# A change to a kernel

A Trainium2 kernel in Tile. Each change is traced through the code before it is run; then its result is given, and at the end why.

## The inputs

The reference program's inputs, by name, type and shape:

~~~text
L0_attn_x: float32 [4, 512, 128]
L0_attn_w_down_q: float32 [64, 128]
L0_attn_w_down_kv: float32 [64, 128]
L0_attn_w_up_q: float32 [1024, 64]
L0_attn_w_up_k: float32 [1024, 64]
L0_attn_w_up_v: float32 [1024, 64]
L0_attn_w_out: float32 [128, 1024]
L0_attn_ln_scale: float32 [128]
L0_attn_ln_bias: float32 [128]
L0_ffn_gate_w: float32 [8, 128]
L0_ffn_gate_b: float32 [8]
L0_ffn_w1: float32 [8, 128, 512]
L0_ffn_b1: float32 [8, 512]
L0_ffn_w3: float32 [8, 128, 512]
L0_ffn_b3: float32 [8, 512]
L0_ffn_w2: float32 [8, 256, 128]
L0_ffn_b2: float32 [8, 128]
L0_ffn_sw1: float32 [128, 512]
L0_ffn_sb1: float32 [512]
L0_ffn_sw3: float32 [128, 512]
L0_ffn_sb3: float32 [512]
L0_ffn_sw2: float32 [256, 128]
L0_ffn_sb2: float32 [128]
L1_attn_Wq: float32 [128, 128]
L1_attn_bq: float32 [128]
L1_attn_Wk: float32 [128, 128]
L1_attn_bk: float32 [128]
L1_attn_Wv: float32 [128, 128]
L1_attn_bv: float32 [128]
L1_attn_Wo: float32 [128, 128]
L1_attn_bo: float32 [128]
L1_attn_beta: float32 [16]
L1_ffn_router_w: float32 [8, 128]
L1_ffn_lora_down: float32 [8, 16, 128]
L1_ffn_lora_up: float32 [8, 128, 16]
L2_attn_W_q: float32 [128, 128]
L2_attn_b_q: float32 [128]
L2_attn_W_k: float32 [128, 128]
L2_attn_b_k: float32 [128]
L2_attn_W_v: float32 [128, 128]
L2_attn_b_v: float32 [128]
L2_attn_W_o: float32 [128, 128]
L2_attn_b_o: float32 [128]
L2_ffn_Wg: float32 [128, 8]
L2_ffn_W1: float32 [8, 128, 512]
L2_ffn_W2: float32 [8, 512, 128]
L3_attn_Wq: float32 [128, 128]
L3_attn_bq: float32 [128]
L3_attn_Wk: float32 [128, 128]
L3_attn_bk: float32 [128]
L3_attn_Wv: float32 [128, 128]
L3_attn_bv: float32 [128]
L3_attn_Wo: float32 [128, 128]
L3_attn_bo: float32 [128]
L3_ffn_W_r: float32 [128, 128]
L3_ffn_W_k: float32 [128, 128]
L3_ffn_W_v: float32 [128, 128]
L3_ffn_mu_r: float32 [128]
L3_ffn_mu_k: float32 [128]
~~~

## The kernel

This version passes the check below. Parts that the changes do not touch are left out, as marked.

~~~python
import math
from contextlib import ExitStack
from types import SimpleNamespace
import numpy as np
import concourse.bass as bass
import concourse.tile as tile
from concourse import mybir
from concourse._compat import with_exitstack
F32 = mybir.dt.float32
AF = mybir.ActivationFunctionType
ALU = mybir.AluOpType
AX = mybir.AxisListType
PSUM = bass.MemoryType.PSUM
P = 128
B, S, D = 4, 512, 128
NT = S // P
EPS = 1e-5
NE = 8
# ... lines 19 to 24 left out
CAP = S // NE
HID = 512
ROOM = B * S + P
def done(b):
    return (b + 1) * 2 * S // P + NE - 1
NTL = done(B - 1)
NEG = -1.0e30
WHOLE = 1.5 * 2.0**23
def shape_constants():
# ... lines 34 to 42 left out
    c["iota"] = np.broadcast_to(np.arange(NE * CAP), (P, NE * CAP))
    c["slot0"] = np.broadcast_to(CAP * np.arange(NE), (P, NE))
    c["slot01"] = np.broadcast_to((2 * CAP * np.arange(NE)[None] + CAP * np.arange(2)[:, None]).ravel(), (P, 2 * NE))
# ... lines 46 to 50 left out
    c["first"] = np.broadcast_to(NE - e, (P, NE))
# ... lines 52 to 93 left out
def laid_out(i):
# ... lines 95 to 98 left out
    w13 = [both(k).reshape(n, D, L0_I, 2).transpose(1, 0, 3, 2) for k in ("w1", "w3")]
# ... lines 100 to 105 left out
    a["w2"] = both("w2").reshape(n, 2, P, D).transpose(2, 0, 1, 3)
# ... lines 107 to 118 left out
        up.append(np.stack([w.T, swapped.T], axis=1))
# ... lines 120 to 167 left out
def tile_macaron(ctx: ExitStack, tc: tile.TileContext, a: dict, out: bass.AP):
# ... lines 169 to 174 left out
    nc.vector.tensor_reduce(top, worst, AX.X, ALU.max)
# ... lines 176 to 179 left out
    bad = look.tile([1, 1], mybir.dt.int32, tag="bad", name="bad")
# ... lines 181 to 188 left out
def program(ctx: ExitStack, tc: tile.TileContext, a: dict, out: bass.AP, worst):
# ... lines 190 to 205 left out
    def load(pool, key, shape=None, rows=None, later=None):
        src = a[key]
        shape = list(src.shape) if shape is None else shape
        t = pool.tile(shape, F32, tag="w_" + key, name="w_" + key)
# ... lines 210 to 262 left out
    def ranks(v, n):
# ... lines 264 to 272 left out
        nc.vector.tensor_reduce(rank, gt, AX.X, ALU.add)
# ... lines 274 to 281 left out
    def exps(logits, n):
        mx = tiny.tile([P, n], F32, tag="mx", name="mx")
        nc.vector.tensor_reduce(mx, logits, AX.X, ALU.max)
# ... lines 285 to 288 left out
    def to_shares(ex, n):
        sm = tiny.tile([P, n], F32, tag="sm", name="sm")
        nc.vector.tensor_reduce(sm, ex, AX.X, ALU.add)
# ... lines 292 to 301 left out
    def expert(w, work, b, e, xnT, comb):
# ... lines 303 to 309 left out
                t1 = work.tile([P, S], F32, tag="t1", name="t1", bufs=3)
# ... lines 311 to 322 left out
        for t in range(NT):
            for c in range(2):
                nc.tensor.matmul(po[:, t * P : (t + 1) * P], lhsT=h[:, c, t * P : (t + 1) * P], rhs=w["w2"][:, e, c, :], start=(c == 0), stop=(c == 1))
# ... lines 326 to 349 left out
    def by_expert(w, rooms, key):
        sorted_x, sorted_y = rooms
        I32 = mybir.dt.int32
# ... lines 353 to 356 left out
        rows = kept([P, B, 2, NT], "rows")
# ... lines 358 to 365 left out
        sent = []
        group = f"rows{key}"
        def apart(k):
            k = k.ins
            if sent:
                tc.declare_no_dep(k, group=group, reason="rows of their own")
            tc.add_to_no_dep_group(group, k)
            sent.append(k)
        def route(b, work, rows_pool=None, slow=False):
# ... lines 375 to 413 left out
            at = work.tile([P, NT, NE], F32, tag="at", name="at")
# ... lines 415 to 418 left out
            nc.vector.tensor_reduce(rows[:, b], mine, AX.X, ALU.add)
# ... lines 420 to 422 left out
            def weigh():
# ... lines 424 to 427 left out
                nc.vector.tensor_reduce(share[:, b], part, AX.X, ALU.add)
# ... lines 429 to 458 left out
        def common(b, work):
# ... lines 460 to 466 left out
                    t1 = work.tile([P, S], F32, tag="t1", name="t1", bufs=3)
# ... lines 468 to 481 left out
            for t in range(NT):
                for c in range(2):
                    nc.tensor.matmul(po[:, t * P : (t + 1) * P], lhsT=h[:, c, t * P : (t + 1) * P], rhs=w["w2"][:, NE, c, :], start=(c == 0), stop=(c == 1))
# ... lines 485 to 495 left out
        def plan(work):
# ... lines 497 to 501 left out
            for e in range(NE):
                r = nc.values_load(ibase[0:1, e : e + 1], engines=(ENG.SP,), min_val=0, max_val=ROOM * NE - P, skip_runtime_bounds_check_because="an expert's end")
# ... lines 504 to 515 left out
            first = work.tile([P, B, NE], F32, tag="first", name="first")
            nc.vector.tensor_reduce(first, low, AX.X, ALU.add)
            ahead = work.tile([P, B], F32, tag="ahead", name="ahead")
            nc.vector.tensor_reduce(ahead, made[:, :B, :], AX.X, ALU.add)
            nc.vector.tensor_tensor(first, first, ahead.unsqueeze(2).to_broadcast([P, B, NE]), ALU.add)
            lead = work.tile([P, B * NE], F32, tag="lead", name="lead")
            by = lead.rearrange("p (b e) -> p b e", b=B)
            nc.vector.tensor_tensor(by, made[:, :B, :], first, ALU.subtract)
            nc.vector.scalar_tensor_tensor(by, by, float(P), w["c_room"].unsqueeze(1).to_broadcast([P, B, NE]), ALU.mult, ALU.add)
            nc.vector.tensor_tensor(run, first, run, ALU.add)
# ... lines 526 to 534 left out
            nc.vector.tensor_reduce(who, steps, AX.X, ALU.add)
# ... lines 536 to 545 left out
            def places():
# ... lines 547 to 555 left out
                for b in range(B):
                    at = []
                    for k, table in enumerate((start, own, other)):
# ... lines 559 to 561 left out
                        nc.vector.tensor_reduce(v, mine, AX.X, ALU.add)
# ... lines 563 to 571 left out
        def tiles(work, iwho, later=()):
# ... lines 573 to 575 left out
            def fetch(u):
                xs = work.tile([P, 2, D], F32, tag="xs", name="xs", bufs=5)
                for k, i in enumerate(units[u]):
                    r = nc.values_load(iwho[0:1, 1, i : i + 1], engines=(ENG.SP,), min_val=0, max_val=ROOM * NE - P, skip_runtime_bounds_check_because="a tile's row")
                    got = nc.sync.dma_start(out=xs[:, k, :], in_=sorted_x[bass.ds(r, P), :]).ins
                    for s in sent:
# ... lines 582 to 604 left out
                nc.vector.tensor_tensor(v[:, :n], pa[:, :n, :], st[u]["t1"][:, :n], ALU.mult)
# ... lines 606 to 614 left out
            def down(u, part):
# ... lines 616 to 626 left out
                for k in range(n):
                    for c in range(2):
                        nc.tensor.matmul(py[:, k * P : (k + 1) * P], lhsT=st[u]["hT"][:, (2 * k + c) * P : (2 * k + c + 1) * P], rhs=w["w2"][:, bass.ds(st[u]["e"][k], 1), c].rearrange("p o d -> p (o d)"), start=(c == 0), stop=(c == 1))
                y = work.tile([P, 2, D], F32, tag="ys", name="ys", bufs=3)
# ... lines 631 to 661 left out
        def back(b, work, late=3):
# ... lines 663 to 666 left out
            for t in range(NT):
                for j in range(2):
                    y = work.tile([P, D], F32, tag="yg", name="yg", bufs=5)
                    nc.gpsimd.indirect_dma_start(out=y, out_offset=None, in_=sorted_y[: done(b) * P, :], in_offset=bass.IndirectOffsetOnAxis(ap=ito[:, b, j, t : t + 1], axis=0), bounds_check=done(b) * P - 1, oob_is_err=False)
                    got.append((t, j, y))
                    if len(got) > late:
# ... lines 673 to 678 left out
    def chain(*parts):
        for p in parts:
            yield from p
# ... lines 682 to 693 left out
    def l0_attn(w, work):
# ... lines 695 to 697 left out
        NP = L0_H // 2
# ... lines 699 to 702 left out
        def begin(b):
# ... lines 704 to 720 left out
            U = work.tile([P, NP, S], F32, tag="U", name="U")
# ... lines 722 to 725 left out
        def prepare(hp, cT):
# ... lines 727 to 737 left out
            for n, _ in heads_of(hp):
                nm = tiny.tile([P, NT], F32, tag="nm", name="nm", bufs=2)
                for t2 in range(NT // 2):
# ... lines 741 to 744 left out
                    nc.vector.tensor_reduce(nm[:, 2 * t2 : 2 * t2 + 2], sc, AX.X, ALU.max, negate=True)
# ... lines 746 to 754 left out
        late = []
        def attend(hp, V, U, sums):
            for n, h in heads_of(hp):
# ... lines 758 to 765 left out
                if late:
                    late.pop()()
# ... lines 768 to 777 left out
                late.append(values)
        def end(b, U, sums):
            late.pop()()
# ... lines 781 to 791 left out
        made = {0: begin(0)}
        in_turns(prepare(0, made[0][0]))
        for n, (b, hp) in enumerate(todo):
            ahead = []
            if n + 1 < len(todo):
                b1, hp1 = todo[n + 1]
                if hp1 == 0:
                    made[b1] = begin(b1)
                ahead = [prepare(hp1, made[b1][0])]
            in_turns(attend(hp, *made[b][1:]), *ahead)
            if hp == NP - 1:
                end(b, *made[b][2:])
# ... lines 804 to 853 left out
    def l0_attn_quick(w, work, head, made, first, early, late):
# ... lines 855 to 857 left out
        NP = L0_H // 2
# ... lines 859 to 875 left out
        def end(b, U, sums):
# ... lines 877 to 904 left out
        raw, qk = first
        ends, begins, side = [], [], iter(())
# ... lines 907 to 915 left out
        for n, (b, hp) in enumerate(todo):
# ... lines 917 to 922 left out
            for half in range(2):
                pTs.append(work.tile([P, 2, 2, S], F32, tag="pT", name="pT", bufs=3))
                for t in (2 * half, 2 * half + 1):
                    if t == NT - 1 and n + 1 < len(todo):
                        if n + 2 < len(todo):
                            b1, hp1 = todo[n + 2]
                            if hp1 == 0:
                                finish(chain(*begins))
# ... lines 931 to 933 left out
            if advance(ends):
                side = late(b - 1)
# ... lines 936 to 944 left out
            if advance(ends):
                side = late(b - 1)
            else:
                aside(2)
            if hp == NP - 1:
                finish(side)
                ends.append(end(b, U, sums))
# ... lines 952 to 957 left out
        finish(chain(*ends))
        return late(B - 1)
    deep = [4]
    def normed_parts(b, work, got, engine=nc.vector, bufs=None):
# ... lines 962 to 979 left out
    def lora(b, w, work):
# ... lines 981 to 994 left out
        gate = tiny.tile([P, 1], F32, tag="gate1", name="gate1", bufs=4)
        nc.vector.tensor_reduce(gate, ex[:, 0, :], AX.X, ALU.add)
# ... lines 997 to 1000 left out
        nc.scalar.activation(dT, pd, AF.Identity, scale=gate)
# ... lines 1002 to 1017 left out
    held = []
    def l1_attn(s, w, work, qkv):
# ... lines 1020 to 1038 left out
        else:
# ... lines 1040 to 1042 left out
            def add_up(m):
                nc.vector.tensor_reduce(scf[:, :, m], prs[m].rearrange("p t (h d) -> p (t h) d", d=DH), AX.X, ALU.add)
# ... lines 1045 to 1053 left out
            nc.vector.tensor_reduce(mx, scf, AX.X, ALU.max)
# ... lines 1055 to 1061 left out
            nc.vector.tensor_reduce(sm, scf, AX.X, ALU.add)
# ... lines 1063 to 1083 left out
    def l1_row(b, w, work, qkv):
        return chain(lora(b, w, work), l1_attn(b, w, work, qkv), lora(b, w, work))
    def padded_attn(n, w, work, causal):
# ... lines 1087 to 1097 left out
        def begin(b):
# ... lines 1099 to 1112 left out
        def prepare(g, xnT, got):
# ... lines 1114 to 1121 left out
            for t in range(NT):
# ... lines 1123 to 1130 left out
                for j2 in range(NJ // 2):
                    nc.vector.tensor_reduce(nm[:, t, 2 * j2 : 2 * j2 + 2, DH], sc[j2][:, :, :cols], AX.X, ALU.max, negate=True)
# ... lines 1133 to 1139 left out
        late = []
        def attend(b, g, U, qa, kT):
            pTs = [work.tile([P, 2, NT, S], F32, tag="pT", name="pT", bufs=2) for _ in range(NJ // 2)]
            for t in range(NT):
# ... lines 1144 to 1154 left out
                if t == 0 and late:
                    late.pop()()
# ... lines 1157 to 1164 left out
            late.append(values)
        def end(b, U):
            late.pop()()
# ... lines 1168 to 1182 left out
        made, ready = {0: begin(0)}, []
        in_turns(prepare(0, made[0][0], ready))
        for n, (b, g) in enumerate(todo):
            ahead, got = [], []
            if n + 1 < len(todo):
                b1, g1 = todo[n + 1]
                if g1 == 0:
                    made[b1] = begin(b1)
                ahead = [prepare(g1, made[b1][0], got)]
            in_turns(attend(b, g, made[b][1], *ready), *ahead)
            if g == NG - 1:
                end(b, made[b][1])
            ready = got
    def heads_at_once(rows, w, work, tasks, w3, late):
# ... lines 1197 to 1206 left out
        def begin(k):
# ... lines 1208 to 1268 left out
        def end(k):
# ... lines 1270 to 1282 left out
        def end_all(k):
# ... lines 1284 to 1288 left out
            xn = late().tile([P, NT, D], F32, tag="xns", name="xns", bufs=2)
            xnT = keep.tile([P, S], F32, tag=f"xnT{b}", name=f"xnT{b}")
            mixed = [late().tile([P, S], F32, tag=f"t{m}", name=f"t{m}") for m in range(2)]
            kT = late().tile([P, S], F32, tag="kT3", name="kT3")
# ... lines 1293 to 1322 left out
            for i in range(2):
                lo = max(cols[i].start, 1)
                for m in (1, 0):
                    t0 = mixed[m]
                    nc.vector.tensor_scalar(t0[:, lo : cols[i].stop], xnT[:, lo - 1 : cols[i].stop - 1], w3["nmu"][:, m : m + 1], None, ALU.mult)
                    nc.vector.scalar_tensor_tensor(t0[:, cols[i]], xnT[:, cols[i]], w3["l3_mu"][:, m : m + 1], t0[:, cols[i]], ALU.mult, ALU.add)
            xr, xk = mixed
            halves = []
            rr = late().tile([P, S], F32, tag="r3", name="r3")
            for i in range(2):
                pkr = big()
                nc.tensor.matmul(pkr[:, 0, :N], lhsT=w3["l3_wk"], rhs=xk[:, cols[i]], start=True, stop=True)
                for j, t in enumerate(tiles[i]):
                    nc.tensor.matmul(pkr[:, 1, j * P : (j + 1) * P], lhsT=xr[:, t * P : (t + 1) * P], rhs=w3["l3_wr"], start=True, stop=True)
# ... lines 1337 to 1342 left out
            for i in range(2):
                pv = spare()
                for j, t in enumerate(tiles[i]):
                    nc.tensor.matmul(pv[:, j * P : (j + 1) * P], lhsT=kT[:, t * P : (t + 1) * P], rhs=w3["l3_wv"], start=True, stop=True)
# ... lines 1347 to 1363 left out
        def add_stream(name, unit, after=(), ready=0.0, first=False):
            s = SimpleNamespace(name=name, unit=unit, after=set(after), ready=ready)
            streams.insert(0 if first else len(streams), s)
        def through_with(name, ready):
            for o in streams:
                if name in o.after:
                    o.after.discard(name)
# ... lines 1371 to 1383 left out
        def side(room):
            while room > 0:
                s = next((s for s in streams if not s.after and s.ready <= now[0]), None)
# ... lines 1387 to 1389 left out
        for name, unit, after in tasks:
            if name.startswith("begin"):
                k = int(name[5:])
                unit = begin(k)
                after = list(after) + ([f"end{k - 2}"] if k > 1 else []) + ([f"begin{k - 1}"] if k else [])
            add_stream(name, unit, after)
            if name.startswith("begin") and k < len(rows) - 1:
                add_stream(f"end{k}", end(k), [f"turn{k}.{NG - 1}"])
        todo = [(k, *s) for k in range(len(rows)) for s in steps_of(k)]
        pTs, waiting, po = {}, [], []
        i = 0
        def values():
            n = waiting.pop(0)
            k, g, parts, ends = todo[n]
# ... lines 1404 to 1407 left out
            if ends:
                U = work.tile([P, S], F32, tag="U", name="U", bufs=3)
# ... lines 1410 to 1414 left out
        while i < len(todo) or waiting or streams:
            going = i < len(todo) and todo[i][0] in made
            if going:
                busy[0] = True
                k, g, parts, ends = todo[i]
# ... lines 1420 to 1433 left out
            elif not going:
                busy[0] = False
                able = [s for s in streams if not s.after]
                s = next((s for s in able if s.ready <= now[0]), None)
                if s is None:
                    s = min(able, key=lambda s: s.ready)
# ... lines 1440 to 1449 left out
    def l2_gates(sh, m, n, gt):
        pick = tiny.tile([P, n, NE], F32, tag="pick", name="pick", bufs=1)
        nc.vector.scalar_tensor_tensor(pick, sh, 0.5, m, ALU.mult, ALU.mult)
        nc.vector.tensor_reduce(gt, pick, AX.X, ALU.add)
# ... lines 1454 to 1461 left out
        nc.tensor.matmul(before, lhsT=w["c_before"], rhs=m, start=True, stop=False)
        nc.tensor.matmul(before[:, 1:, :], lhsT=w["c_ones"], rhs=sofar, start=False, stop=True)
    def l2_slots(before, m, n, first, none):
        pos = tiny.tile([P, n, NE], F32, tag="pos", name="pos", bufs=1)
        nc.vector.tensor_tensor(pos, before, m, ALU.mult)
        place = tiny.tile([P, n], F32, tag="place", name="place", bufs=2)
        nc.vector.tensor_reduce(place, pos, AX.X, ALU.add)
        slot = tiny.tile([P, n], F32, tag="slot", name="slot", bufs=2)
        k = first.shape[1]
        split = lambda v: v.rearrange("p (i t) e -> p i t e", i=k)
        at = tiny.tile([P, n, NE], F32, tag="at2", name="at2", bufs=1)
        nc.vector.tensor_tensor(split(at), split(m), first.unsqueeze(2).to_broadcast([P, k, n // k, NE]), ALU.mult)
        nc.vector.tensor_reduce(slot, at, AX.X, ALU.add)
        nc.vector.tensor_tensor(slot, slot, place, ALU.add)
        nc.vector.tensor_scalar(place, place, float(CAP), float(none), ALU.is_ge, ALU.mult)
        nc.vector.tensor_tensor(slot, slot, place, ALU.add)
        return slot
    def l2_ffn(w, work, rows):
        routes, rest = l2_parts(w, work, rows)
        return chain(together(*routes) if len(rows) == 2 else chain(*routes), rest)
    def l2_parts(w, work, rows):
        NP = NE // 2
        NH = HID // P
        nr = len(rows)
        Xe = work.tile([P, NE, nr, CAP], F32, tag="Xe", name="Xe")
        gates = [work.tile([P, NT], F32, tag=f"gate{i}", name=f"gate{i}") for i in range(nr)]
        sent = [work.tile([P, NP, S], F32, tag=f"sent{i}", name=f"sent{i}") for i in range(nr)]
        def route(i, b):
            got = []
            yield from normed_parts(b, work, got, nc.scalar, 2)
            xn, xnT = got
            lg = tiny.tile([P, NT, NE], F32, tag="lg", name="lg", bufs=2)
            l2_shares(xnT, w, lg)
            sh = exps(lg, NT)
            yield
            to_shares(sh, NT)
            m = chosen(sh, NT, 1)
            l2_gates(sh, m, NT, gates[i])
            pp = one()
            before = pp[:, : NT * NE].rearrange("p (t e) -> p t e", t=NT)
            l2_counts(before, m, l2_sofar(m, 1)[:, 0], w)
            slot = l2_slots(before, m, NT, w["c_slot0"].unsqueeze(1), 2 * NE * CAP)
            px = one()
            ds = []
            for t in range(NT):
                d = work.tile([P, NE * CAP], F32, tag="disp", name="disp", bufs=8)
                nc.vector.tensor_scalar(d, w["c_iota"], slot[:, t : t + 1], None, ALU.is_equal)
                nc.tensor.matmul(px, lhsT=xn[:, t, :], rhs=d, start=(t == 0), stop=(t == NT - 1))
                ds.append(d)
            nc.scalar.copy(Xe[:, :, i, :], px.rearrange("p (e c) -> p e c", e=NE))
            for q in range(NP):
                pt = one()
                for t in range(NT):
                    nc.tensor.transpose(pt[:, t * P : (t + 1) * P], ds[t][:, q * P : (q + 1) * P], ident)
                nc.scalar.copy(sent[i][:, q, :], pt)
                yield
        def rest():
            EO = work.tile([P, NP, nr, D], F32, tag="EO", name="EO")
            per = 512 // (nr * CAP)
            for q in range(NP):
                hs = []
                for e in (2 * q, 2 * q + 1):
                    h = work.tile([P, NH, nr, CAP], F32, tag="h2", name="h2", bufs=3)
                    for c0 in range(0, NH, per):
                        ph = one()
                        for m in range(per):
                            c = c0 + m
                            nc.tensor.matmul(ph[:, m * nr * CAP : (m + 1) * nr * CAP], lhsT=w["l2_w1"][:, e, c * P : (c + 1) * P], rhs=Xe[:, e].rearrange("p b c -> p (b c)"), start=True, stop=True)
                        nc.scalar.activation(h[:, c0 : c0 + per].rearrange("p m b c -> p (m b c)"), ph, AF.Gelu_apprx_tanh)
                    hs.append(h)
                    yield
                po = one()
                for m in range(2):
                    for i in range(nr):
                        for c in range(NH):
                            nc.tensor.matmul(po[64 * m : 64 * m + 64, i * D : (i + 1) * D], lhsT=hs[m][:, c, i, :], rhs=w["l2_w2"][:, 2 * q + m, c, :], start=(c == 0), stop=(c == NH - 1))
                nc.vector.tensor_copy(EO[:, q].rearrange("p b d -> p (b d)"), po[:, : nr * D])
                yield
            for i, b in enumerate(rows):
                po = one()
                for t in range(NT):
                    for q in range(NP):
                        nc.tensor.matmul(po[:, t * P : (t + 1) * P], lhsT=sent[i][:, q, t * P : (t + 1) * P], rhs=EO[:, q, i, :], start=(q == 0), stop=(q == NP - 1))
                for t in range(NT):
# ... lines 1546 to 1555 stand in the diff
        nr = len(rows)
        n = nr * NT
# ... lines 1558 to 1565 stand in the diff
            finish(layernorm_parts(x[b], xn))
            yield 0.0, 5.0, 3.7
        xnTs = []
        for b, xn in zip(rows, xns):
            xnT = keep.tile([P, S], F32, tag=f"xnT{b}", name=f"xnT{b}")
            nc.scalar.copy(xnT, transposed(xn))
            xnTs.append(xnT)
            yield 0.5, 0.9, 0.0
        for i in range(nr):
            l2_shares(xnTs[i], w, lg[:, i * NT : (i + 1) * NT, :])
            if i < nr - 1:
                yield 0.9, 0.0, 0.2
        sh = to_shares(exps(lg, n), n)
        best = tiny.tile([P, n], F32, tag="best", name="best", bufs=1)
        nc.vector.tensor_reduce(best, sh, AX.X, ALU.max)
        nc.vector.tensor_scalar(gates, best, 0.5, None, ALU.mult)
        order = tiny.tile([P, n, NE], F32, tag="order", name="order", bufs=1)
        nc.vector.tensor_tensor(order, sh, wide(best, n), ALU.is_equal)
        nc.vector.tensor_tensor(order, order, w["c_first"].unsqueeze(1).to_broadcast([P, n, NE]), ALU.mult)
        nc.vector.tensor_reduce(best, order, AX.X, ALU.max)
        m = work.tile([P, n, NE], F32, tag=tag("chosen"), name="chosen2")
        nc.vector.tensor_tensor(m, order, wide(best, n), ALU.is_equal)
        sofar = l2_sofar(m, nr)
        yield 0.9, 5.0, 3.0
        pp = one()
        before = pp[:, : n * NE].rearrange("p (t e) -> p t e", t=n)
        for i in range(nr):
            r = slice(i * NT, (i + 1) * NT)
            l2_counts(before[:, r, :], m[:, r, :], sofar[:, i], w)
        first = w["c_slot01"].rearrange("p (i e) -> p i e", i=2) if nr == 2 else w["c_slot0"].unsqueeze(1)
        slot = l2_slots(before, m, n, first, 4 * none)
        nc.vector.tensor_tensor(slot, slot, w["c_spare"] if nr == 2 else w["c_spare0"], ALU.min)
        nc.vector.tensor_copy(islot, slot)
        yield 0.9, 2.5, 1.6
        for i in range(nr):
            for t in range(NT):
                k = nc.gpsimd.indirect_dma_start(out=xs[:, :], out_offset=bass.IndirectOffsetOnAxis(ap=islot[:, i * NT + t : i * NT + t + 1], axis=0), in_=xns[i][:, t, :], in_offset=None, bounds_check=2 * none - 1, oob_is_err=False).ins
                if sent:
                    tc.declare_no_dep(k, group=key, reason="slots of their own")
                tc.add_to_no_dep_group(key, k)
# ... lines 1606 to 1612 stand in the diff
        nr = len(rows)
# ... lines 1614 to 1626 stand in the diff
            for j in range(4):
                nc.tensor.transpose(pt[:, j * P : (j + 1) * P], X[:, 4 * q + j, :], ident)
            nc.vector.tensor_copy(flat[:, 512 * q : 512 * q + 512], pt)
# ... lines 1630 to 1636 stand in the diff
                ph = spare().rearrange("p (j c m) -> p j c m", j=2, c=NH)
            for j in range(2):
                for c in range(NH):
                    nc.tensor.matmul(ph[:, j, c, :], lhsT=w["l2_w1"][:, 2 * q + j, c * P : (c + 1) * P], rhs=XT[:, 2 * q + j, :], start=True, stop=True)
            nc.vector.tensor_copy(h, ph)
            hs.append(h)
            yield 1.8, 0.0 if q < NE // 2 - 1 else 2.0, 0.6 * nr
        for h in hs:
            nc.scalar.activation(h, h, AF.Gelu_apprx_tanh)
        yield 0.0, 2.5 + 2.0 * nr, 0.0
        if nr == 2:
            for q in range(2):
                y = work.tile([P, 4, D], F32, tag=tag("y"), name="y", bufs=2)
                for j2 in range(2):
                    py = spare()
                    for j in range(2):
                        e = 4 * q + 2 * j2 + j
                        for c in range(NH):
                            nc.tensor.matmul(py[:, j * D : (j + 1) * D], lhsT=hs[e // 2][:, e % 2, c, :], rhs=w["l2_w2"][:, e, c, :], start=(c == 0), stop=(c == NH - 1))
                    nc.vector.tensor_copy(y[:, 2 * j2 : 2 * j2 + 2, :], py[:, : 2 * D].rearrange("p (e d) -> p e d", e=2))
                    if j2:
# ... lines 1658 to 1664 stand in the diff
                    for c in range(NH):
                        for j in range(2):
                            nc.tensor.matmul(py[64 * j : 64 * j + 64, q * D : (q + 1) * D], lhsT=hs[2 * q2 + q][:, j, c, :], rhs=w["l2_w2"][:, 4 * q2 + 2 * q + j, c, :], start=(c == 0), stop=(c == NH - 1), tile_position=(0, 64 * j))
                nc.vector.tensor_copy(y[:, 2 * q2 : 2 * q2 + 2, :], py[:, : 2 * D].rearrange("p (q d) -> p q d", q=2))
# ... lines 1669 to 1674 stand in the diff
            v = x[rows[i]][:, t, :]
# ... lines 1676 to 1682 stand in the diff
                    add()
                yield 0.0, 1.1, 0.3
        while late:
            add()
        yield 0.0, 2.0, 0.7
    def l3_others(w, pool):
        nmu = pool.tile([P, 2], F32, tag="nmu", name="nmu")
        nc.vector.tensor_scalar(nmu, w["l3_mu"], -1.0, 1.0, ALU.mult, ALU.add)
        w["nmu"] = nmu
    def l3_ffn(b, w, get, last):
        work = get()
        mu, nmu = w["l3_mu"], w["nmu"]
        xn = work.tile([P, NT, D], F32, tag="xns", name="xns", bufs=2)
        finish(layernorm_parts(x[b], xn))
        yield 0.0, 5.0, 3.7
        xnT = keep.tile([P, S], F32, tag=f"xnT{b}", name=f"xnT{b}")
        nc.scalar.copy(xnT, transposed(xn))
        mixed = []
        for m in (1, 0):
            t0 = work.tile([P, S], F32, tag=f"t{m}", name=f"t{m}")
            nc.vector.memset(t0[:, 0:1], 0.0)
            nc.vector.tensor_scalar(t0[:, 1:], xnT[:, : S - 1], nmu[:, m : m + 1], None, ALU.mult)
            nc.vector.scalar_tensor_tensor(t0, xnT, mu[:, m : m + 1], t0, ALU.mult, ALU.add)
            mixed.append(t0)
        xk, xr = mixed
        yield 0.5, 3.2, 2.3
        pk = spare()
        nc.tensor.matmul(pk, lhsT=w["l3_wk"], rhs=xk, start=True, stop=True)
        kT = work.tile([P, S], F32, tag="kT3", name="kT3")
        nc.scalar.activation(kT, pk, AF.Relu)
        nc.vector.tensor_tensor(kT, kT, kT, ALU.mult)
        yield 0.9, 1.1, 0.3
        pr = spare()
        for t in range(NT):
            nc.tensor.matmul(pr[:, t * P : (t + 1) * P], lhsT=xr[:, t * P : (t + 1) * P], rhs=w["l3_wr"], start=True, stop=True)
        r = work.tile([P, S], F32, tag="r3", name="r3")
        nc.scalar.activation(r, pr, AF.Tanh, scale=0.5)
        yield 0.9, 1.1, 0.3
        pv = spare()
        for t in range(NT):
            nc.tensor.matmul(pv[:, t * P : (t + 1) * P], lhsT=kT[:, t * P : (t + 1) * P], rhs=w["l3_wv"], start=True, stop=True)
        nc.vector.scalar_tensor_tensor(r, r, 1.0, pv, ALU.add, ALU.mult)
        nc.vector.scalar_tensor_tensor(x[b], quads(r), 0.25, x[b], ALU.mult, ALU.add)
        if last:
            nc.sync.dma_start(out=out[b * S : (b + 1) * S, :].rearrange("(t p) d -> p t d", p=P), in_=x[b])
        yield 0.9, 1.8, 1.4
    def loads(pool, keys, bcast=(), later=None):
        w = {k: load(pool, k, later=later) for k in keys}
        for k in bcast:
            w[k] = load(pool, k, [P, a[k].shape[1]], rows=P, later=later)
        return w
    def l1_weights(pool):
        w1 = loads(pool, ["router_w", "lora_down", "lora_up", "c_own", "l1_wqkv", "l1_wo"], ["l1_bqkv", "l1_bo", "l1_beta"])
        l1_scaled(w1, pool)
        return w1
    def sub(f, w, *args):
        with tc.tile_pool(name="work", bufs=1, reuse_waits="tile") as work:
            f(w, work, *args)
    attn_keys = ["w_down", "w_up_qk", "w_out", "ln_scale", "ln_bias", "c_rope"]
    with tc.tile_pool(name="w0", bufs=1, reuse_waits="tile") as wp:
        if worst is None:
            w0 = loads(wp, ["gate_w", "w13", "b1", "b3", "w2", "b2", "c_ones"] + attn_keys, ["gate_b"])
            wv = wp.tile([P, L0_H * L0_DH], F32, tag="w_up_v", name="w_up_v")
            nc.sync.dma_start(out=wv[64:128, :], in_=a["w_up_v"])
            nc.sync.dma_start(out=wv[:L0_H, :], in_=a["c_pair"])
            w0["w_up_v"] = w0["c_pair"] = wv
            sub(l0_ffn, w0)
            sub(l0_attn, w0)
            sub(l0_ffn, w0)
        else:
            w0 = loads(wp, ["gate_w", "c_before", "c_ones", "c_room"], ["gate_b"])
            behind, later = [], []
            head = tc.alloc_tile_pool(name="attn", bufs=1, reuse_waits="tile")
            w0.update(loads(head, [k for k in attn_keys if k != "w_up_qk"] + ["c_pick0", "c_spread0"], later=behind))
            w0["w_up_qk"] = head.tile([P, L0_H * L0_DH], F32, tag="w_up_qk", name="w_up_qk")
            behind.append((w0["w_up_qk"], a["w_up_qk"][:, 0, :]))
            w0.update(loads(wp, ["w13", "bs", "w2", "b2_wide"], later=later))
            later += behind
            dram = ctx.enter_context(tc.tile_pool(name="rooms", bufs=1, space=bass.MemoryType.DRAM))
            rooms = [dram.tile([r, D], F32, tag=t, name=t) for t, r in (("sorted_x", ROOM * NE), ("sorted_y", NTL * P))]
            pair_rooms = [[dram.tile([4 * S, D], F32, tag=t, name=t) for t in (f"pair_x{i}", f"pair_y{i}")] for i in range(2)]
            row_rooms = [[dram.tile([2 * S, D], F32, tag=t, name=t) for t in (f"row_x{b}", f"row_y{b}")] for b in range(B)]
            with tc.tile_pool(name="work", bufs=1, reuse_waits="tile") as work:
# ... lines 1766 to 1773 left out
                mix = by_expert(w0, rooms, 1)
                routes = [mix.route(b, wp, work if b == B - 1 else None) for b in range(B)]
                shared = [mix.common(b, work) for b in range(B)]
                fold = mix.fold()
                rest = chain(fold, *shared)
# ... lines 1779 to 1784 left out
                finish(chain(*routes))
                iwho, places = mix.plan(work)
# ... lines 1787 to 1796 left out
                first, second = chain(places, mix.back(0, wp), l0_begin(0, w0, head, made, 1), projected()), mix.back(1, wp)
                for _ in mix.tiles(work, iwho, later[3:]):
                    if not mix.ready(0):
                        step(places)
                    elif next(first, first) is first and mix.ready(1):
                        step(second)
                values_to_outputs(w0, pairs)
                finish(chain(first, second))
                zeros = work.tile([P, D], F32, tag="zeros", name="zeros")
                nc.gpsimd.memset(zeros, 0.0)
                for px, py in pair_rooms:
                    for e in range(NE):
                        nc.sync.dma_start(out=px[e * P : (e + 1) * P, :], in_=zeros)
                        nc.sync.dma_start(out=py[2 * S + e * P : 2 * S + (e + 1) * P, :], in_=zeros)
                for px, py in row_rooms:
                    for e in range(NT):
                        nc.sync.dma_start(out=px[e * P : (e + 1) * P, :], in_=zeros)
                        nc.sync.dma_start(out=py[S + e * P : S + (e + 1) * P, :], in_=zeros)
            mix2 = by_expert(w0, rooms, 2)
            with tc.tile_pool(name="work", bufs=1, reuse_waits="tile") as work:
                with tc.manual_schedule(engines={mybir.EngineType.PE}):
                    rest = l0_attn_quick(w0, work, head, made, pair01, [iter(())] + [mix.back(b, wp) for b in range(2, B)], lambda b: mix2.route(b, wp, slow=(b < B - 1)))
            head.release()
            right = [tc.alloc_tile_pool(name=n, bufs=k, side="right", reuse_waits="tile") for n, k in (("tiny2", 4), ("w1", 1))]
            w1 = l1_weights(right[1])
            with tc.tile_pool(name="work", bufs=1, reuse_waits="tile") as work:
                w0.update(loads(work, ["c_place", "c_stride"]))
                with tc.tile_pool(name="common", bufs=1, side="right", reuse_waits="tile") as cw:
                    shared = [mix2.common(b, cw) for b in range(B)]
                    in_turns(rest, chain(*shared[:3]))
                    iwho, places = mix2.plan(work)
                    finish(shared[3])
                smalls.append(right[0])
                right.append(tc.alloc_tile_pool(name="l1", bufs=1, side="right", reuse_waits="tile"))
                deep[0] = 3
                qkv = [None] * B
                l1 = [chain(mix2.back(b, right[2]), l1_row(b, w1, right[2], qkv)) for b in range(B)]
                live = list(range(B))
                for _ in mix2.tiles(work, iwho):
                    step(places)
                    for b in live[:3]:
                        if mix2.ready(b) and next(l1[b], live) is live:
                            live.remove(b)
    with tc.tile_pool(name="w13", bufs=1, reuse_waits="tile") as wp:
        if worst is None:
            smalls.append(ctx.enter_context(tc.tile_pool(name="tiny2", bufs=4, side="right")))
        behind = []
        w2 = loads(wp, ["c_ones", "c_before", "l2_wg", "c_slot0", "c_slot01", "c_spare", "c_spare0", "c_first"], later=behind)
        w2.update(loads(wp, ["l2_w1", "l2_w2"], later=behind))
        wa = loads(wp, ["c_sel", "c_back"] if worst is None else ["c_turn", "c_tri"], later=behind)
        if worst is None:
            wa.update(loads(wp, ["c_mask_qk", "c_mask_kq"], later=behind))
        s = "" if worst is None else "s"
        for n in ("l2", "l3"):
            wa.update(loads(wp, [f"{n}_{k}" for k in ("wq" + s, "wk" + s, "wv", "wo" + s, "bq" + s, "bk" + s)], [f"{n}_bv", f"{n}_bo"], later=behind))
        w3 = loads(wp, ["l3_mu"], later=behind)
        for k in "rkv":
            w3["l3_w" + k] = load(wp, "l3f_w" + k, later=behind)
        for t, src in behind:
            nc.sync.dma_start(out=t, in_=src)
        l3_others(w3, wp)
        if worst is None:
            def rows_of_l1(w, work):
                w1, qkv = l1_weights(work), [None] * B
                finish(chain(*[l1_row(b, w1, work, qkv) for b in range(B)]))
            sub(rows_of_l1, None)
        if worst is None:
            for n, causal in (("l2", True), ("l3", False)):
                def mixture(w, work):
                    w["c_iota"] = load(work, "c_iota")
                    finish(l2_ffn(w, work, range(B)))
                sub(mixture, w2)
                if not causal:
                    sub(lambda w, work: finish(chain(*[l3_ffn(b, w, lambda: work, False) for b in range(B)])), w3)
                sub(lambda w, work: padded_attn(n, w, work, causal), wa)
            sub(lambda w, work: finish(chain(*[l3_ffn(b, w, lambda: work, True) for b in range(B)])), w3)
        else:
            rows = [(n, b, causal) for n, causal in (("l2", True), ("l3", False)) for b in range(B)]
            with tc.tile_pool(name="work", bufs=1, reuse_waits="tile") as work:
                pools = []
                def late():
                    return pools[0]
                def change():
                    for p in reversed(right[1:]):
                        p.release()
# ... lines 1882 to 1900 stand in the diff
                late().release()
            right[0].release()
def kernel(**inputs):
    import concourse.bacc as _bacc
    from concourse.bass_utils import run_bass_kernel_spmd as _run
    nc = _bacc.Bacc("TRN2", target_bir_lowering=False, num_devices=1)
    arrays, args = {}, {}
    for name, v in laid_out({k: np.asarray(v) for k, v in inputs.items()}).items():
        arrays[f"in_{name}"] = v
        args[name] = nc.dram_tensor(f"in_{name}", v.shape, mybir.dt.from_np(v.dtype), kind="ExternalInput").ap()
    out = nc.dram_tensor("out", (B * S, D), F32, kind="ExternalOutput").ap()
    with tile.TileContext(nc) as tc:
        tile_macaron(tc, args, out)
    r = _run(nc, [arrays], core_ids=[0])
    return r.results[0]["out"].reshape(B, S, D)
~~~

## The check

Each version is built for the chip and then run in the instruction-level simulator with its race detector on. The run must end, and the outputs must be finite and agree with the reference within bounds. A version can fail by a data race, a semaphore race, a deadlock, NaN or inf, wrong values, a read of memory that it has not written, or a refusal by the build. The simulator fills memory that was never written with NaN and refuses most reads of bytes that still belong to an earlier tile. Tile gives a tile its slot at its first write; tiles of one tag take their slots in the order in which the code first writes them, while other ready work may be reordered; a deadlock over slots is found when the kernel is built.

## Change 1, to the kernel above

~~~diff
--- before.py
+++ after.py
@@ -1546,10 +1546,10 @@
                     nc.vector.scalar_tensor_tensor(x[b][:, t, :], po[:, t * P : (t + 1) * P], gates[i][:, t : t + 1], x[b][:, t, :], ALU.mult, ALU.add)
                 yield
         return [route(i, b) for i, b in enumerate(rows)], rest()
-    def l2_mixed(w, get, rows, rooms, key):
+    def l2_mixed(w, get, rows, rooms, key, bufs):
         sent = []
         gates, islot = [], []
-        return l2_sent(w, get, rows, rooms, key, sent, gates, islot), l2_taken(w, get, rows, rooms, sent, gates, islot)
+        return l2_sent(w, get, rows, rooms, key, sent, gates, islot), l2_taken(w, get, rows, rooms, sent, bufs), l2_added(get, rows, rooms, gates, islot)
     def l2_sent(w, get, rows, rooms, key, sent, gates, islot):
         work = get()
         xs, ys = rooms
@@ -1558,8 +1558,8 @@
         none = nr * NE * CAP
         tag = lambda s: f"{s}_{nr}"
         lg = work.tile([P, n, NE], F32, tag=tag("lg"), name="lg2")
-        gates.append(work.tile([P, n], F32, tag=tag("gate"), name="gate2", bufs=2))
-        islot.append(work.tile([P, n], mybir.dt.int32, tag=tag("islot"), name="islot", bufs=2))
+        gates.append(work.tile([P, n], F32, tag=tag("gate"), name="gate2", bufs=4))
+        islot.append(work.tile([P, n], mybir.dt.int32, tag=tag("islot"), name="islot", bufs=4))
         gates, islot = gates[0], islot[0]
         xns = [keep.tile([P, NT, D], F32, tag="xn", name="xns", bufs=3) if nr == 1 else work.tile([P, NT, D], F32, tag=tag("xns"), name="xns", bufs=2) for _ in range(nr)]
         for b, xn in zip(rows, xns):
@@ -1606,7 +1606,7 @@
                 sent.append(k)
                 if t % 2:
                     yield 0.0, 2.1, 0.0
-    def l2_taken(w, get, rows, rooms, sent, gates, islot):
+    def l2_taken(w, get, rows, rooms, sent, bufs):
         work = get()
         xs, ys = rooms
         NH = HID // P
@@ -1614,13 +1614,12 @@
         none = nr * NE * CAP
         nq = none // P
         tag = lambda s: f"{s}_{nr}"
-        gates, islot = gates[0], islot[0]
-        X = work.tile([P, nq, D], F32, tag=tag("X"), name="X", bufs=2)
+        X = work.tile([P, nq, D], F32, tag=tag("X"), name="X", bufs=2 * bufs)
         ld = nc.sync.dma_start(out=X, in_=xs[:none, :].rearrange("(q p) d -> p q d", p=P)).ins
         for k in sent:
             tc.add_manual_dep(ld, k.name, mybir.DependencyInfo(mybir.DependencyClass.Sync, mybir.DependencyReason.DATA), reason="all tokens' slots")
         yield 0.0, 5.0, 0.0
-        XT = work.tile([P, NE, nr * CAP], F32, tag=tag("X"), name="XT", bufs=2)
+        XT = work.tile([P, NE, nr * CAP], F32, tag=tag("X"), name="XT", bufs=2 * bufs)
         flat = XT.rearrange("p e c -> p (e c)")
         for q in range(nr):
             pt = spare()
@@ -1630,7 +1629,7 @@
             yield 0.5, 1.0, 0.7
         hs = []
         for q in range(NE // 2):
-            h = work.tile([P, 2, NH, nr * CAP], F32, tag=tag("hr"), name="hr", bufs=NE // 2)
+            h = work.tile([P, 2, NH, nr * CAP], F32, tag=tag("hr"), name="hr", bufs=bufs * NE // 2)
             if nr == 2:
                 ph = big().rearrange("p j (c m) -> p j c m", c=NH)
             else:
@@ -1658,7 +1657,7 @@
                         nc.sync.dma_start(out=ys[4 * q * P : (4 * q + 4) * P, :].rearrange("(e p) d -> p e d", p=P), in_=y)
                     yield 1.8, 0.0 if j2 == 0 or q == 0 else 5.0, 0.5
         else:
-            y = work.tile([P, NE // 2, D], F32, tag=tag("X"), name="y", bufs=2)
+            y = work.tile([P, NE // 2, D], F32, tag=tag("X"), name="y", bufs=2 * bufs)
             for q2 in range(2):
                 py = spare()
                 for q in range(2):
@@ -1669,6 +1668,12 @@
                 if q2:
                     nc.sync.dma_start(out=ys[:none, :].rearrange("(q p) d -> p q d", p=P), in_=y)
                 yield 1.8, 5.0 if q2 else 0.0, 0.5
+    def l2_added(get, rows, rooms, gates, islot):
+        work = get()
+        ys = rooms[1]
+        nr = len(rows)
+        none = nr * NE * CAP
+        gates, islot = gates[0], islot[0]
         late = []
         def add():
             i, t, y = late.pop(0)
@@ -1676,7 +1681,7 @@
             tc.keep_in_program_order(nc.vector.scalar_tensor_tensor(v, y, gates[:, i * NT + t : i * NT + t + 1], v, ALU.mult, ALU.add))
         for i in range(nr):
             for t in range(NT):
-                y = work.tile([P, D], F32, tag=tag("yg"), name="yg", bufs=4)
+                y = work.tile([P, D], F32, tag=f"yg_{nr}", name="yg", bufs=4)
                 nc.gpsimd.indirect_dma_start(out=y, out_offset=None, in_=ys[:, :], in_offset=bass.IndirectOffsetOnAxis(ap=islot[:, i * NT + t : i * NT + t + 1], axis=0), bounds_check=2 * none - 1, oob_is_err=False)
                 late.append((i, t, y))
                 if len(late) > 2:
@@ -1882,19 +1887,22 @@
                     pools.append(tc.alloc_tile_pool(name="late", bufs=1, side="right", reuse_waits="tile"))
                     yield 0.0, 0.0, 0.0
                 tasks = []
+                def mixture(n, b, after):
+                    first = n < B
+                    send, take, add = l2_mixed(w2, (lambda: work) if first else late, (b,), row_rooms[b], f"slots{n}", 1 if first else 2)
+                    tasks.append((f"send{n}", send, [after] + ([] if first else ["change"]) + ([f"send{n - 1}"] if n else [])))
+                    k = n - 1 if first else n - 2
+                    tasks.append((f"take{n}", take, [f"send{n}"] + ([f"take{k}"] if k >= 0 else [])))
+                    tasks.append((f"mix{n}", add, [f"take{n}"] + ([f"mix{n - 1}"] if n else [])))
                 for b in range(B):
                     tasks.append((f"first{b}", l1[b] if b in live else iter(()), ["first0"] if b == 3 else []))
-                    send, take = l2_mixed(w2, lambda: work, (b,), row_rooms[b], f"slots{b}")
-                    tasks.append((f"send{b}", send, [f"first{b}"] + ([f"send{b - 1}"] if b else [])))
-                    tasks.append((f"mix{b}", take, [f"send{b}"] + ([f"mix{b - 1}"] if b else [])))
+                    mixture(b, b, f"first{b}")
                     tasks.append((f"begin{b}", None, [f"mix{b}"]))
                 tasks.append(("change", change(), [f"first{b}" for b in range(B)]))
-                for i in range(2):
-                    ends = [f"end{2 * i}", f"end{2 * i + 1}"]
-                    tasks.append((f"mixes{i}", chain(*l2_mixed(w2, late, (2 * i, 2 * i + 1), pair_rooms[i], f"slots01{i}")), ends + ["change"] + (["mixes0"] if i else [])))
-                    for b in (2 * i, 2 * i + 1):
-                        tasks.append((f"channels{b}", l3_ffn(b, w3, late, False), [f"mixes{i}"] + ([f"channels{b - 1}"] if b else [])))
-                        tasks.append((f"begin{B + b}", None, [f"channels{b}"]))
+                for b in range(B):
+                    mixture(B + b, b, f"end{b}")
+                    tasks.append((f"channels{b}", l3_ffn(b, w3, late, False), [f"mix{B + b}", "change"] + ([f"channels{b - 1}"] if b else [])))
+                    tasks.append((f"begin{B + b}", None, [f"channels{b}"]))
                 tasks += [(f"channels{B + b}", l3_ffn(b, w3, late, True), [f"end{B + b}", f"channels{B + b - 1}"]) for b in range(B - 1)]
                 with tc.manual_schedule(engines={mybir.EngineType.PE}):
                     heads_at_once(rows, wa, work, tasks, w3, late)
~~~

### Trace

1. The diff, hunk by hunk.
- Hunk 1: `l2_mixed` gains `bufs` and returns three generators: send, take, add.
- Hunk 2: tags `gate_{nr}` and `islot_{nr}` go from 2 to 4 slots.
- Hunk 3: `l2_taken` loses `gates, islot` and gains `bufs`. Tag `X_{nr}` (X, XT) has `2 * bufs` slots.
- Hunk 4: tag `hr_{nr}` has `bufs * NE // 2` slots.
- Hunk 5: `y` of the one-row branch, tag `X_1`, has `2 * bufs` slots.
- Hunk 6: new `l2_added` sets `work`, `ys`, `nr`, `none`, `gates`, `islot`.
- Hunk 7: `tag("yg")` becomes `f"yg_{nr}"`.
- Hunk 8: `mixture(n, b, after)` makes the tasks send, take and mix. The second layer (n = 4..7) runs one row at a time, in pool `late`, with `bufs` 2, in `row_rooms[b]` rather than `pair_rooms[i]`.

2. Names. Is every name defined where it now stands? `l2_added` uses `work`, `ys`, `nr`, `none`, `rows`, `x`, `gates`, `islot`, all set in it or enclosing it. `gates[0]` is read at the first step of the generator. `mix{n}` follows `take{n}`, which follows `send{n}`, where `gates.append` has run. In the task loop only names starting with `begin` or `end` are special, and `end{k}` exists for k < 7, so `end0..end3` are there. `l2_sent` gets `late` only after `change`, so `pools[0]` exists; take and mix come later still.

3. Task graph. Does it hold a cycle? `send4` needs `end0`, `change`, `send3`. `take4` needs `send4` and `take2` (k = n − 2), `take5` needs `take3`, `take6` needs `take4`, `take7` needs `take5`. `mix4` needs `take4` and `mix3`. `channels0` needs `mix4`; `begin4` needs `channels0`, `end2`, `begin3`. Every edge points to a lower index or an earlier stage, so the graph is acyclic.

4. Slots of the first layer, pool `work`, `bufs` 1. `X_1` has 2 slots: X takes the first, XT the second, and y reuses X's slot. X's last readers are the transposes, traced before y is written. `take{n}` waits for `take{n-1}` to be traced whole, so the next X waits only for XT's readers, the `ph` matmuls already traced. `hr_1` has 1·8//2 = 4 slots for the 4 `h` tiles of one take. `gate_1` and `islot_1` have 4 slots for rows 0..3, so none is reused.

5. Slots of the second layer, pool `late`, `bufs` 2. At most two takes are open, since `take{n}` waits for `take{n-2}`. `X_1` has 4 slots and each take allocates 3 tiles. With take4 and take5 interleaved, the order may be X4, XT4, X5, XT5, y4. y4 needs a freed slot, and X4 is free after its transposes, already traced. Each take holds at most two live tiles: X with XT, then XT with y, and XT's readers precede y's first write. Two takes need at most 4. `hr_1` has 2·8//2 = 8 slots for 2·4 tiles. `yg_1` has 4 slots, the `late` list pops above 2, and the mixes are serial. No slot wait points forward in trace order.

6. Tag `xn` in `keep`, 3 slots, is now also used by send4..7 (`nr == 1`). Its readers, the transposes and the four scatters, are all inside the same send, and sends are serial. Other users of that tag are in lines left out.

7. Space. Per partition in `late`, before: `X_2` 2·4096, `hr_2` 4·4096, `xns_2` 2·2048, `y_2` 2·2048 = 32768 bytes. After: `X_1` 4·2048, `hr_1` 8·2048 = 24576 bytes. The pool shrinks; `work` gains two small slots in each of two tags. `ph` now comes from `spare()` as [P, 2, 4, 64] = 512 fp32, one bank.

8. DRAM reuse. `row_rooms[b]` was used once and now serves n = b and n = 4 + b. `none` = 512, and each room has 1024 rows. The zero fill covers `px[0:512]` and `py[512:1024]`. In the second use, `xs[:512]` holds first-layer tokens in the slots that nobody fills. Those values are finite layer-norm rows. Each slot is its own matmul column, so they affect only their own row of `ys`. The gather by `islot` reads rows the same send filled, or spare rows at 512 and above, which `ys[:none]` never overwrites and which stay zero. Values are unchanged and nothing unwritten is read.

9. Are the second scatters into `xs` ordered after the first layer's load and scatters? The rooms are tiles of a DRAM pool, so Tile tracks their accesses. For these scatters the code lifts dependencies only by `tc.declare_no_dep(k, group=key, ...)`, and only `if sent:`. The keys are `slots0..3` and `slots4..7`, so the exemption names only scatters of the same send. The first scatter of send4 has no exemption. The data chain orders all four as well: take0's load → transposes → `ys` store → gather → `add()` into `x[0]` → begin0/end0 → `layernorm_parts(x[b], xn)` in send4 → `in_=xns[i][:, t, :]`. The load was itself held behind send0's scatters by `tc.add_manual_dep(ld, k.name, ...)`. Each link waits for completion, which the Trainium skill, "DMA: Bandwidth & Descriptors", names as the only order between DMAs.

10. Is take4's load behind all four scatters of send4? `sent` is a fresh list per `l2_mixed` call. `for k in sent: tc.add_manual_dep(ld, ...)` runs when take4 starts, after send4 is traced whole, so four edges are drawn.

11. Is the second store to `ys[:none, :]` behind the first gathers? mix0's gathers feed `add()` into `x[0]`, and take4's y derives from `x[0]` through send4. The new gather in mix4 reads `ys[:, :]` after take4's store in trace order, a tracked read after write on the tile with no exemption declared.

12. Order on `x[b]` and `xnT{b}`. send(4+b) reads `x[b]` after `end{b}`. mix(4+b) adds into it, then `channels{b}`, then `begin{4+b}`: the same sequence per row as the removed `mixes{i}` gave, minus the wait on the partner row, whose data it no longer touches. The constants `c_slot0` and `c_spare0` are picked by `nr`, and the capacity stays 64 per expert and row.

13. PSUM with two takes interleaved. Each `pt`, `ph`, `py` comes from `spare()` and has its reading copy traced before the next `yield`, so none stays live across another stream's turn. The body of `spare()` is left out. In `py` the two quadrant pairs (j = 0, 1) hold separate groups, and q runs outside c.

14. Weighing. Names resolve, the task graph is acyclic, slot counts cover the two open takes, and space falls in `late`. The riskiest new access is the second round of scatters into `row_rooms[b][0]`. It is closed by the distinct key `f"slots{n}"`, by `tc.add_manual_dep(ld, k.name, ...)`, and by the data chain through `x[b]`. A slot deadlock from the new interleaving under the fixed PE order remains possible through lines left out, but no printed line shows one. The version is expected to pass.

Verdict before the run: it passes the check (chance of passing: 80 in 100).

### Result

The version passed the check. It also gave the right result on a Trainium2 chip.

## Why change 1 passed

A near version deadlocked:

~~~text
DeadlockException: Deadlock detected!
Tile t1_10489 (needed by I-10490, InstMemset from kernel.py::1708) is waiting for a slot of tag 't1' (without tag= or offset=, a tile's tag is its name) of pool 'late' (bufs=1); all of that tag's slots are held by t1_10115.
Tile t0_10493 (needed by I-10494, InstMemset from kernel.py::1708) is waiting for a slot of tag 't0' (without tag= or offset=, a tile's tag is its name) of pool 'late' (bufs=1); all of that tag's slots are held by t0_10119.
Tile gate2_9737 (needed by I-9970, InstTensorScalarPtr from kernel.py::1581) is waiting for a slot of tag 'gate_1' of pool 'late' (bufs=2); all of that tag's slots are held by gate2_8993, gate2_9403.
[cut]
~~~

From that version to this one:

~~~diff
--- before.py
+++ after.py
@@ -1559,6 +1559,6 @@
         tag = lambda s: f"{s}_{nr}"
         lg = work.tile([P, n, NE], F32, tag=tag("lg"), name="lg2")
-        gates.append(work.tile([P, n], F32, tag=tag("gate"), name="gate2", bufs=2))
-        islot.append(work.tile([P, n], mybir.dt.int32, tag=tag("islot"), name="islot", bufs=2))
+        gates.append(work.tile([P, n], F32, tag=tag("gate"), name="gate2", bufs=4))
+        islot.append(work.tile([P, n], mybir.dt.int32, tag=tag("islot"), name="islot", bufs=4))
         gates, islot = gates[0], islot[0]
         xns = [keep.tile([P, NT, D], F32, tag="xn", name="xns", bufs=3) if nr == 1 else work.tile([P, NT, D], F32, tag=tag("xns"), name="xns", bufs=2) for _ in range(nr)]
~~~

In the second layer, splitting the add into `l2_added` moved the last readers of `gates` and `islot` out of the chained task `mixes{i}` into `mix{n}`, a task apart from the send. `l2_sent` writes both tiles, but `send{n}` waits only for `[after]`, `change` and `send{n - 1}`, never directly for a mix of its own layer. In pool `late`, send4 to send7 can therefore all be traced while earlier gates are still held.

The lines `tag=tag("gate"), name="gate2", bufs=4` and `tag=tag("islot"), name="islot", bufs=4` give one slot to each of the four sends of a pool, so no first write of these tags waits for a slot. The check states that a tile takes its slot at its first write; Tile releases the slot only after all accessors of the tile.

With `bufs=2` the message shows gate2_9737 waiting for 'gate_1' of 'late', held by gate2_8993 and gate2_9403. These are likely send6 against send4 and send5. The waiting write, at line 1581, is `nc.vector.tensor_scalar(gates, best, 0.5, None, ALU.mult)`, and the holders' readers are the `add()` calls. The message is cut, so the full cycle is not printed; it likely closes through the fixed PE order. The waits on 't1' and 't0' are likely downstream, since those lines do not differ. In the kernel before the change, `mixes{i}` chained each send with its own adds, `mixes1` waited for `mixes0`, and `late` made only two `gate_2` tiles, so two slots sufficed there. The chip run also gave the right result.

The trace in hindsight. Steps 4 and 5 decided it, as slot counts, but the deciding count was only half made. Step 4 counted `gate_1` and `islot_1` for pool `work`. Step 5 never counted them for `late`, where the near version deadlocked: four sends, four slots. No step that bears on the verdict is false. Two small slips remain: step 1 merges the third and fourth hunks, so its later hunk numbers are off by one, and step 2 calls names starting with `end` special in the task loop, which tests only for `begin`. The recount holds: 8192 + 16384 + 4096 + 4096 = 32768 bytes before, 8192 + 16384 = 24576 after. Step 5's "No slot wait points forward" did not cover these two tags. Steps 6 and 13 rested on left-out lines (other users of `xn`, the body of `spare()`). The result settles those doubts and step 14's possible deadlock for this build.

To carry over. When a change moves the last reader of a tagged tile into a later task, count how many producer tasks can be traced before that reader, in every pool that uses the tag, and compare the count with `bufs`.
